# A change to a kernel

A Trainium2 kernel in raw Bass. Each change is traced through the code before it is run; then its result is given, and at the end why.

## The inputs

From the reference program:

~~~python
kernel_name = 'mk_xattn_ffn_d1_seqx_r8_4426e5'
~~~

The reference program's inputs, by name, type and shape:

~~~text
x: float32 [64, 128, 128]
ctx_1024: float32 [64, 120, 128]
mask_BxS2_bf0: bool [64, 120]
L0_xattn_Wq: float32 [128, 128]
L0_xattn_bq: float32 [128]
L0_xattn_Wk: float32 [128, 128]
L0_xattn_bk: float32 [128]
L0_xattn_Wv: float32 [128, 128]
L0_xattn_bv: float32 [128]
L0_xattn_Wo: float32 [128, 128]
L0_xattn_bo: float32 [128]
L0_ffn_Wr: float32 [8, 128]
L0_ffn_W1: float32 [8, 128, 512]
L0_ffn_b1: float32 [8, 512]
L0_ffn_W2: float32 [8, 512, 128]
L0_ffn_b2: float32 [8, 128]
~~~

## The kernel

This version passes the check below. Parts that the changes do not touch are left out, as marked.

~~~python
from contextlib import ExitStack
import concourse.bass as bass
from concourse import mybir
F32 = mybir.dt.float32
F32R = mybir.dt.float32r
U32 = mybir.dt.uint32
I32 = mybir.dt.int32
BF16 = mybir.dt.bfloat16
ALU = mybir.AluOpType
ACT = mybir.ActivationFunctionType
AX = mybir.AxisListType
P = 128
MASKED = -float(2**100)
EPS = 1e-5
class At:
    def __init__(self, pair, parity):
        self.pair, self.parity = pair, parity
# ... lines 18 to 20 left out
    def count(self, each, more=0):
        return self.pair * (2 * each) + (self.parity * each + more)
    def uses(self, each, more=0):
        return self.pair * each + (each + more)
def moe_attention(nc, x, ctx, mask, Wq, bq, Wk, bk, Wv, bv, Wo, bo, Wr, W1, b1, W2, b2, out):
    B, S, D = x.shape
    KL = ctx.shape[1]
    E, _, HID = W1.shape
# ... lines 29 to 35 stand in the diff
    NTOK = B * S
    TN = TB // P
    NT = (2 * NTOK + E * (TB - 1)) // TB
    REGION = NTOK + TB
    SPARE = E * REGION
# ... lines 41 to 44 left out
    N2 = 2 * S
    K2 = 2 * KL
    KW = 256
    with ExitStack() as st:
        sb = lambda name, shape, dt=F32: st.enter_context(nc.sbuf_tensor(name, shape, dt))
        sem = lambda name: st.enter_context(nc.semaphore(name))
        two = lambda name: [sem(f"{name}{k}") for k in range(2)]
        xres = sb("xres", [P, B, D])
        x2s = sb("x2s", [P, N2])
        ctxin = [sb(f"ctxin{k}", [KL, 2, D]) for k in range(2)]
        xn = [sb(f"xn{k}", [P, 2, D]) for k in range(2)]
        rows = [sb(f"rows{k}", [P, 2, 2, ROW]) for k in range(2)]
# ... lines 57 to 67 stand in the diff
        pt_all = [sb(f"pt{k}", [P, J, S]) for k in range(NP)]
        pt = [p[0:KL] for p in pt_all]
        mx = sb("mx", [P, 2, G, J])
        negm = [sb(f"negm{k}", [J * G * 2, 2, S], F32R) for k in range(2)]
        ots = [sb(f"ots{k}", [P, G, S]) for k in range(2)]
# ... lines 73 to 92 stand in the diff
        ident = sb("ident", [P, P])
        wrT = sb("wrT", [P, E])
        wrraw = sb("wrraw", [E, D])
# ... lines 96 to 113 left out
        before = sb("before", [P, E], BF16)
# ... lines 115 to 143 left out
        b1tile = [sb(f"b1tile{k}", [P, HC]) for k in range(2)]
        b2tile = [sb(f"b2tile{k}", [P, 1]) for k in range(2)]
        idt = [sb(f"idt{k}", [P, TN], I32) for k in range(2)]
        idn = [sb(f"idn{k}", [P, TN], I32) for k in range(2)]
# ... lines 148 to 157 stand in the diff
        NY = 4
        wflat = flat(wsp, "p k w n").bitcast(F32).rearrange("p (k b d) -> p k b d", k=NY, b=TN)
        yin = [pt_all, [wflat[:, k] for k in range(NY)]]
        bank = [st.enter_context(nc.psum_tensor(f"bank{k}", [P, 512], F32)) for k in range(8)]
        wide = bank[0:3]
        scores = bank[3:5]
        heads = bank[5]
        small = bank[6:8]
        ysum = (bank[5], bank[7])
# ... lines 167 to 181 stand in the diff
        ot_taken, ott_full, rc_done, on_done = sem("ot_taken"), sem("ott_full"), sem("rc_done"), sem("on_done")
        ont_full, ont_taken, wo_full, x1_done = sem("ont_full"), sem("ont_taken"), sem("wo_full"), sem("x1_done")
        x2t_full, x2t_taken, rl_full, rl_taken = sem("x2t_full"), sem("x2t_taken"), sem("rl_full"), sem("rl_taken")
        top_max, top_sub, top_exp, top_chain, routed = (sem(k) for k in ("top_max", "top_sub", "top_exp", "top_chain", "routed"))
        pos_full, pos_taken, pos_chain, pos_done, hot_done, kept = (
            sem(k) for k in ("pos_full", "pos_taken", "pos_chain", "pos_done", "hot_done", "kept"))
        scat, rows2, ids_done = two("scat"), sem("rows2"), sem("ids_done")
        zrow_done, spare_done, b_in = sem("zrow_done"), sem("spare_done"), sem("b_in")
        wraw_in, wsplit, wsave = sem("wraw_in"), sem("wsplit"), sem("wsave")
        cnt_full, tables, tail_done = sem("cnt_full"), sem("tables"), sem("tail_done")
        x_tile, w1_tile, w2_tile, y_out = two("x_tile"), two("w1_tile"), two("w2_tile"), two("y_out")
        xt_full, xt_hi, xt_lo, id_done, idn_done = (sem(k) for k in ("xt_full", "xt_hi", "xt_lo", "id_done", "idn_done"))
        h_full, h_hi, h_val, h_lo = sem("h_full"), sem("h_hi"), sem("h_val"), sem("h_lo")
# ... lines 195 to 199 left out
        maskd = nc.dram_tensor("maskd", (B, KL), F32R, kind="Internal").ap()
# ... lines 201 to 218 left out
        def alone(eng, semaphore, value):
            if not isinstance(value, int):
                value = eng.to_reg(value)
                eng.wait_ge(ident_done, 2)
            eng.wait_ge(semaphore, value)
# ... lines 224 to 227 left out
        def exists(s, back):
            return s is None or 0 <= s + back < NCH
        block = st.enter_context(nc.Block())
        @block.sync
        def _(sp):
            def load_x(c):
                sp.dma_start(xres[:, bass.ds(c.count(2), 2), :],
                             x[bass.ds(c.count(2), 2), :, :].rearrange("b s d -> s b d")).then_inc(x_in[c.parity], 16)
            load_x(At(0, 0))
# ... lines 237 to 243 stand in the diff
            sp.dma_start(braw[E * HC:E * HC + E, :], b2).then_inc(b_in, 16)
            sp.dma_start(bvb[:, :], bv.rearrange("(a n) -> a n", a=1).to_broadcast([P, D])).then_inc(w_in2, 16)
            sp.dma_start(bob[:, :], bo.rearrange("(a n) -> a n", a=1).to_broadcast([P, D])).then_inc(w_in2, 16)
            def load_ctx(c):
                sp.dma_start(ctxin[c.parity][:, :, :],
                             ctx[bass.ds(c.count(2), 2), :, :].rearrange("b s d -> s b d")).then_inc(ctx_in[c.parity], 16)
# ... lines 250 to 253 left out
            sp.dma_start(maskd.bitcast(F32), maskf[:, :].bitcast(F32)).then_inc(mask_dram, 16)
            sp.wait_ge(mask_dram, 16)
            sp.wait_ge(zrow_done, 2)
            sp.dma_start(xd[SPARE:SPARE + TB, :].rearrange("(p n) w -> p n w", p=P), zrows[:, :, :]).then_inc(spare_done, 16)
            def slot(s, n):
                if n in WSLOTS:
                    e = WSLOTS[n]
                    if e >= 1:
                        sp.wait_ge(wsplit, 2 * e)
# ... lines 263 to 276 stand in the diff
                    load_x(s + 4)
# ... lines 278 to 300 stand in the diff
            slots(sp, slot)
            sp.wait_ge(tables, 1)
            for e in range(E):
                row = sp.value_load(tab_t[0:1, e:e + 1], min_val=0, max_val=SPARE - TB)
                sp.dma_start(xd[bass.ds(row, TB), :].rearrange("(p n) w -> p n w", p=P), zrows[:, :, :]).then_inc(tail_done, 16)
# ... lines 306 to 312 left out
            def step(t, n):
                ahead = range(0, 4) if n == -1 else (3,)
                for d in ahead:
                    if has(n, d - 1):
                        em = expert(t + (d - 1))
                    if has(n, d):
                        f = t + d
                        e = expert(f)
                        row = sp.value_load(tab_r[0:1, bass.ds(f.count(1), 1)], min_val=0, max_val=SPARE)
# ... lines 322 to 348 left out
            def load_y(k, q):
                for i in range(2):
                    sp.dma_start(yin[i][k][:, :, :],
                                 yd[bass.ds(q * TB + i * NTOK, TB), :].rearrange("(b t) d -> t b d", t=P)).then_inc(y_in[k], 16)
# ... lines 353 to 359 left out
        def _(pool):
            g = nc.gpsimd
            g.memset(ident[:, :], 0.0).then_inc(ident_done, 1)
            pool.wait_ge(ident_done, 1)
# ... lines 364 to 371 stand in the diff
            for k in range(2):
                g.memset(vs[k][:, :, :, DH:DH + 1], 1.0).then_inc(vs_zero, 1)
# ... lines 374 to 379 left out
            g.memset(zrows[:, :, D:D + 1].bitcast(I32), NOWHERE).then_inc(zrow_done, 1)
            for k in range(2):
                g.memset(rows[k][:, :, :, D:ROW], 0.0).then_inc(kept, 1)
# ... lines 383 to 388 left out
            def slot(s, n):
                if exists(n, 2):
# ... lines 391 to 394 left out
                    for b in range(2):
                        xb = xres[:, bass.ds(c.count(2, b), 1), :]
                        last = g.tensor_tensor(xb, xb, bob[:, :].rearrange("p (a d) -> p a d", a=1), ALU.add)
                    last.then_inc(xbo_done, 1)
                if exists(n, 2):
# ... lines 400 to 406 stand in the diff
                if n in WSLOTS:
                    e = WSLOTS[n]
# ... lines 409 to 411 left out
                    g.tensor_scalar(wsp[:, 0], hid[:], 1.0, 0.0, ALU.mult, ALU.add).then_inc(wsplit, 1)
                    pool.wait_ge(wsplit, 2 * e + 1)
                    g.tensor_tensor(wsp[:, 1], hid[:], wsp[:, 0], ALU.subtract).then_inc(wsplit, 1)
                if exists(n, -1):
# ... lines 416 to 418 left out
                    g.tensor_scalar(rw[:, :, 1, 0:D], rw[:, :, 0, 0:D], 1.0, 0.0, ALU.mult, ALU.add).then_inc(rows2, 1)
# ... lines 420 to 459 left out
        def _(dve):
            v = nc.vector
            chain = [0]
            def link(ins):
                chain[0] += 1
                ins.then_inc(dve_chain, 1)
                dve.wait_ge(dve_chain, chain[0])
            def put(ins):
                chain[0] += 1
                ins.then_inc(dve_chain, 1)
            def settle():
                dve.wait_ge(dve_chain, chain[0])
            def normalise(m, first):
                s, k = m
                src = small[0][:, :].rearrange("p (h r) -> p h r", h=H)
# ... lines 475 to 481 left out
                v.tensor_tensor(on[:], src[:, :, 0:DH],
                                rden[:].rearrange("p g (j a) -> p (g j) a", a=1).to_broadcast([P, H, DH]),
                                ALU.mult).then_inc(on_done, 1)
            def residual(m):
# ... lines 486 to 488 left out
                xb = xres[:, bass.ds(s.count(2, k), 1), :].rearrange("p a d -> p (a d)")
                v.tensor_tensor(xb, small[1][:, 0:D], xb, ALU.add).then_inc(x1_done, 1)
            def slot(s, n):
# ... lines 492 to 514 stand in the diff
                        return
# ... lines 516 to 530 left out
                def route(k):
                    if not exists(n, -2):
                        return
                    if k == 0:
                        dve.wait_ge(rl_taken, r.count(1, 1))
                        v.tensor_copy(pick[:, :].rearrange("p (b k) -> p b k", b=2), tidx[:, :, 0:2]).then_inc(top_chain, 1)
                    elif k == 1:
                        dve.wait_ge(top_exp, r.count(1, 1))
                        v.tensor_reduce(tsum[:, :], tope[:], op=ALU.add, axis=AX.X).then_inc(top_chain, 1)
                    elif k == 2:
                        dve.wait_ge(top_chain, r.count(6, 2))
                        v.reciprocal(tinv[:, :], tsum[:, :]).then_inc(top_chain, 1)
                    elif k == 3:
                        if exists(n, -3):
                            dve.wait_ge(pos_done, r.count(1))
                        for b in range(2):
                            last = v.tensor_tensor(hot[:, b], pick[:, 2 * b:2 * b + 2].rearrange("p (k a) -> p k a", a=1).to_broadcast([P, 2, E]),
                                                   eidx[:].rearrange("p (a e) -> p a e", a=1).to_broadcast([P, 2, E]), ALU.is_equal)
                        last.then_inc(top_chain, 1)
                    elif k == 4:
                        dve.wait_ge(top_chain, r.count(6, 4))
                        v.tensor_tensor(rows[r.parity][:, :, :, D + 1], tope[:, :, 0:2],
                                        tinv[:].rearrange("p (b a) -> p b a", a=1).to_broadcast([P, 2, 2]),
                                        ALU.mult).then_inc(routed, 1)
                        if exists(n, -3):
                            dve.wait_ge(pos_chain, r.count(3))
                        v.tensor_tensor(taken[:], hot[:, :, 0, :], hot[:, :, 1, :], ALU.add).then_inc(top_chain, 1)
                    else:
                        dve.wait_ge(top_chain, r.count(6, 5))
                        v.tensor_tensor(taken2[:, :], taken[:, 0, :], taken[:, 1, :], ALU.add).then_inc(top_chain, 1)
# ... lines 561 to 592 left out
                def norm_x1():
                    if exists(n, -1):
# ... lines 595 to 598 left out
                        if exists(n, -3):
                            dve.wait_ge(scat[m.parity], m.uses(64, -64))
                        for b in range(2):
                            last = v.tensor_scalar(rows[m.parity][:, b:b + 1, 0, 0:D], xres[:, bass.ds(m.count(2, b), 1), :],
                                                   mv[:, 2 + b, 0:1], ys[1][:, 2 + b:3 + b], ALU.subtract, ALU.mult)
                        last.then_inc(ln2_done, 1)
# ... lines 605 to 616 stand in the diff
                    residual((s, -1))
                route(4)
                todo = []
                if exists(n, 3):
                    f = s + 3
                    dve.wait_ge(x_in[f.parity], f.uses(16))
# ... lines 623 to 634 left out
                route(5)
                if todo:
                    alone(dve, ln_chain, (s + 3).count(LN, 1))
# ... lines 638 to 656 stand in the diff
                        newton(2 * u + 3)
# ... lines 658 to 673 left out
                if exists(n, -1):
# ... lines 675 to 685 left out
                    v.tensor_tensor(topd[:], top[:], top[:, :, 0:1].to_broadcast([P, 2, E]), ALU.subtract).then_inc(top_sub, 1)
# ... lines 687 to 694 stand in the diff
            link(v.memset(stats[:], 1.0))
            dve.wait_ge(ident_done, 2)
# ... lines 697 to 725 stand in the diff
            dve.wait_ge(bo_done, 3)
# ... lines 727 to 741 stand in the diff
            v.tensor_copy(wrT[:, :], small[0][:, 0:E]).then_inc(prep, 1)
            dve.wait_ge(kept, 9)
            put(v.tensor_copy(tri[:, :], trif[:, :]))
# ... lines 745 to 793 left out
            def combine(k, it):
                q = it * NY + k
                dve.wait_ge(y_in[k], it * 32 + 32)
                for i, done in enumerate((fin_a, fin_b)):
# ... lines 798 to 800 left out
                    v.tensor_tensor(xb, yin[i][k][:, :, :], xb, ALU.add).then_inc(done, 1)
            with dve.Fori(0, NQ // NY) as it:
                for k in range(NY):
                    combine(k, it)
# ... lines 805 to 827 stand in the diff
                    if t >= NP or n != 0:
                        act.wait_ge(pv_done, s.count(8, t - NP + 1))
                    a.activation(pt[t % NP][:].rearrange("p j q -> p (j q)"), scores[t % 2][0:KL, :], ACT.Exp,
# ... lines 831 to 839 stand in the diff
                    if t < 7:
# ... lines 841 to 848 stand in the diff
                        if n == -1:
                            act.wait_ge(vs_zero, 4)
                        act.wait_ge(v_full, c.count(1, 1))
                        if n is None or n >= 1:
                            act.wait_ge(pv_done, s.count(8))
                        a.activation(vs[c.parity][:, :, :, 0:DH].rearrange("p b h d -> p (b h) d"),
                                     small[0][0:KL, 0:2 * D].rearrange("p (b h d) -> p (b h) d", b=2, h=H), ACT.Copy).then_inc(v_taken, 1)
                    if t == 2 and exists(n, 2):
                        f = s + 2
                        act.wait_ge(tx_full, f.count(1, 1))
                        if n is None or n >= 0:
                            act.wait_ge(hl_done, s.count(1, 1))
                            act.wait_ge(v_full, s.count(1, 1))
                        a.activation(xcT[f.parity][:, 0:N2 + K2], small[1][:, 0:N2 + K2], ACT.Copy).then_inc(tx_taken, 1)
# ... lines 863 to 893 left out
            def step(t, n):
# ... lines 895 to 897 left out
                for c in range(HC):
                    if has(n, 1):
                        if c == 0:
                            act.wait_ge(w1_tile[f.parity], f.uses(32))
                        bias = b1tile[f.parity][:, c:c + 1]
# ... lines 903 to 910 left out
            with act.Fori(0, NQ) as q:
                act.wait_ge(fin_b, q + 1)
                act.dma_start(out[bass.ds(q * TN, TN), :, :].rearrange("b s d -> s b d"),
                              xres[:, bass.ds(q * TN, TN), :]).then_inc(out_done, 16)
            act.wait_ge(out_done, 16 * NQ)
        @block.tensor
        def _(pe):
            t_ = nc.tensor
            pe.wait_ge(ident_done, 2)
            pe.wait_ge(w_in, 7 * 16)
            pe.wait_ge(b_in, 32)
            t_.transpose(small[0][:, 0:E], wrraw[:, :], ident[0:E, 0:E]).then_inc(wr_T, 1)
            nb = E * (HC + 1)
            t_.transpose(small[0][:, E:E + nb], braw[:, :], ident[0:nb, 0:nb]).then_inc(wr_T, 1)
            pe.wait_ge(w_in2, 32)
# ... lines 926 to 955 stand in the diff
                    pe.wait_ge(nm_split, 2)
                elif n != -1:
                    pe.wait_ge(on_done, (c + -1).count(2))
                for b in range(2):
                    last = t_.matmul(small[0][0:KL, b * D:(b + 1) * D],
                                     xcT[c.parity][:, N2 + b * KL:N2 + (b + 1) * KL], wraw[:, 2, :], start=True, stop=True)
                last.then_inc(v_full, 1)
# ... lines 963 to 967 left out
            def turn_on(s, k):
                pe.wait_ge(on_done, s.count(2, k + 1))
                t_.transpose(small[1][:, 0:S], on[:].rearrange("p h d -> p (h d)"), ident[:, :]).then_inc(ont_full, 1)
# ... lines 971 to 991 stand in the diff
                if g == 0 and not (n == 0 and b == 0):
                    pe.wait_ge(ot_taken, s.count(2, b))
                for j in range(J):
                    last = t_.matmul(heads[R * j:R * j + R, g * S:(g + 1) * S], vs[s.parity][:, b, G * g + j, :],
                                     pt[t % NP][:, j, :], start=True, stop=True, tile_position=(0, R * j))
# ... lines 997 to 1012 stand in the diff
                    turn_on(s, -1)
# ... lines 1014 to 1018 left out
                for t in range(8):
                    if exists(n, 0):
# ... lines 1021 to 1030 stand in the diff
                        pe.wait_ge(ctx_in[f.parity], f.uses(16))
                        if exists(n, -1):
# ... lines 1033 to 1035 left out
                        for b in range(2):
                            t_.transpose(small[1][:, b * S:(b + 1) * S], xn[f.parity][:, b, :], ident[:, :])
# ... lines 1038 to 1046 stand in the diff
                        else:
                            pe.wait_ge(x1_done, s.count(2, 0) if exists(n, -1) else 2 * NCH)
# ... lines 1049 to 1051 left out
                        for b in range(2):
                            dst = small[1][:, 16 + b * E:16 + (b + 1) * E]
# ... lines 1054 to 1070 left out
                    if exists(n, -1) and t == 6:
                        pe.wait_ge(ln2_done, s.count(1))
                        pe.wait_ge(on_done, s.count(2, 1 if exists(n, 0) else 0))
                        for b in range(2):
                            last = t_.transpose(small[0][:, b * S:(b + 1) * S], rows[1 - s.parity][:, b, 0, 0:D], ident[:, :])
                        last.then_inc(x2t_full, 1)
# ... lines 1077 to 1083 stand in the diff
                            pe.wait_ge(on_done, 1)
                        else:
                            pe.wait_ge(x2t_taken, s.count(1))
                        t_.transpose(small[0][0:J * G * 2, 0:S], mx[:].rearrange("p b g j -> p (b g j)"), ident[:, :]).then_inc(nm_full, 1)
# ... lines 1088 to 1169 left out
~~~

## The check

Each version is built for the chip and then run in the instruction-level simulator with its race detector on. The run must end, and the outputs must be finite and agree with the reference within bounds. A version can fail by a data race, a semaphore race, a deadlock, NaN or inf, wrong values, a read of memory that it has not written, or a refusal by the build. The simulator fills memory that was never written with NaN and refuses most reads of bytes that still belong to an earlier tile.

## Change 1, to the kernel above

~~~diff
--- before.py
+++ after.py
@@ -29,7 +29,9 @@
     H, DH = 16, 8
     G, J = 4, 4
     R = 32
-    HI2, MHI, MLO, MSK = 16, 24, 25, 26
+    MSK, MHI, MLO = 96, 100, 104
+    USED = 112
+    UNITS, PROJ = 9, 5
     NCH = B // 2
     HC = HID // P
     TB = 512
@@ -57,11 +59,9 @@
         xcT = [sb(f"xcT{k}", [P, N2 + KW]) for k in range(2)]
         xcTh = [sb(f"xcTh{k}", [P, N2 + KW], F32R) for k in range(2)]
         xcTl = [sb(f"xcTl{k}", [P, N2 + KW], F32R) for k in range(2)]
-        part = [sb(f"part{k}", [P, 2 * N2], F32R) for k in range(2)]
-        qs = [sb(f"qs{k}", [P, 2, G, S], F32R) for k in range(2)]
-        ks = [sb(f"ks{k}", [P, G, K2], F32R) for k in range(2)]
-        qb = [sb(f"qb{k}", [P, 2, G, J, S], F32R) for k in range(2)]
-        kb = [sb(f"kb{k}", [P, G, J, K2], F32R) for k in range(2)]
+        comp = sb("comp", [P, 4, KW], F32R)
+        dense = [sb(f"dense{k}", [P, G, 2, KW], F32R) for k in range(2)]
+        blk = [sb(f"blk{k}", [P, G, J, 2, KW], F32R) for k in range(2)]
         vs_all = [sb(f"vs{k}", [P, 2, H, R]) for k in range(2)]
         vs = [v[0:KL] for v in vs_all]
         NP = 4
@@ -73,20 +73,15 @@
         rden = sb("rden", [P, G, J])
         on = sb("on", [P, H, DH])
         onT = sb("onT", [P, S])
-        wq3 = [sb(f"wq{k}", [P, G, J, R], F32R) for k in ("hi", "lo")]
-        wk3 = [sb(f"wk{k}", [P, G, J, R], F32R) for k in ("hi", "lo")]
-        wst = [o[:].rearrange("p g (j r) -> p g j r", j=J) for o in ots]
+        wq2 = [sb(f"wq{k}", [P, D], F32R) for k in ("hi", "lo")]
+        wk2 = [sb(f"wk{k}", [P, D], F32R) for k in ("hi", "lo")]
         wraw = sb("wraw", [P, 4, D])
-        brow = sb("brow", [3, 2, D])
-        bst = [p[0:3].rearrange("p g (j r) -> p g j r", j=J) for p in pt_all]
-        augw = part[0][0:3, :].rearrange("p (g j r) -> p g j r", g=G, j=J)
-        aug = [sb(f"aug{k}", [P, G, J, R], F32R) for k in "qk"]
-        augx = [sb(f"augx{k}", [P, KW], F32R) for k in range(2)]
+        brow = sb("brow", [2, 2, D])
+        augw = sb("augw", [2, D], F32R)
+        aug = [sb(f"aug{k}", [P, D], F32R) for k in "qk"]
         ones2 = sb("ones2", [P, N2], F32R)
         masku = sb("masku", [B, KL], mask.dtype)
         maskf = sb("maskf", [B, KL], F32R)
-        keep = sb("keep", [3, 1])
-        rowsel = [sb(f"rowsel{k}", [P, 1]) for k in "qk"]
         bvb = sb("bvb", [P, D])
         bvT = sb("bvT", [P, P])
         bob = sb("bob", [P, D])
@@ -148,10 +143,10 @@
         sht = [sb(f"sht{k}", [P, TN]) for k in range(2)]
         shn = [sb(f"shn{k}", [P, TN]) for k in range(2)]
         flat = lambda t, spec: t[:].rearrange(f"{spec} -> p ({spec[2:]})")
-        kflat = [flat(kb[k], "p g j n") for k in range(2)]
+        kflat = [blk[k][:].rearrange("p g j w n -> p (g j w n)") for k in range(2)]
         wtile = [kflat[k][:, 0:4 * HID].rearrange("p (k w n) -> p k w n", k=2, w=2) for k in range(2)]
         xTh, xTl = ([kflat[k][:, 4 * HID + i * TB:4 * HID + (i + 1) * TB] for k in range(2)] for i in range(2))
-        hhl = flat(qb[0], "p b g j q").rearrange("p (k c t) -> p k c t", k=2, c=HC)
+        hhl = kflat[0][:, 4 * HID + 2 * TB:4 * HID + 2 * TB + 2 * HC * TB].rearrange("p (k c t) -> p k c t", k=2, c=HC)
         xrow = [rows[k][:].rearrange("p a b w -> p (a b) w") for k in range(2)]
         yT = flat(ots[0], "p g q")
         yrow = [vs_all[0][:, k].rearrange("p h r -> p (h r)").rearrange("p (n d) -> p n d", n=TN) for k in range(2)]
@@ -167,15 +162,15 @@
         w_in, w_in2 = sem("w_in"), sem("w_in2")
         x_in, ctx_in = two("x_in"), two("ctx_in")
         mask_in, mask_f, mask_dram = sem("mask_in"), sem("mask_f"), sem("mask_dram")
-        mask_row = two("mask_row")
         ident_done, pool_done, bo_done = sem("ident_done"), sem("pool_done"), sem("bo_done")
-        wst_zero, wst_done, wst_hi, vs_zero = sem("wst_zero"), sem("wst_done"), sem("wst_hi"), sem("vs_zero")
+        wst_hi, vs_zero = sem("wst_hi"), sem("vs_zero")
         prep = sem("prep")
         wr_T, prep2 = sem("wr_T"), sem("prep2")
         lnx_done, ln2_done, ln_chain, dve_chain = sem("lnx_done"), sem("ln2_done"), sem("ln_chain"), sem("dve_chain")
         tx_full, tx_taken, hi_done, hl_done, xbo_done = (sem(k) for k in ("tx_full", "tx_taken", "hi_done", "hl_done", "xbo_done"))
-        w_full, w_part, w_free = sem("w_full"), sem("w_part"), sem("w_free")
-        qblk, kblk, mrow = two("qblk"), two("kblk"), two("mrow")
+        w_full, w_free = sem("w_full"), sem("w_free")
+        comp_hi, comp_lo, drow_set = sem("comp_hi"), sem("comp_lo"), sem("drow_set")
+        drow, blks, mrow = two("drow"), two("blks"), two("mrow")
         v_full, v_taken = sem("v_full"), sem("v_taken")
         mx_done, nm_full, nm_split = sem("mx_done"), sem("nm_full"), sem("nm_split")
         b_full, exp_done, pv_done = sem("b_full"), sem("exp_done"), sem("pv_done")
@@ -237,7 +232,7 @@
             for k, w in enumerate((Wq, Wk, Wv, Wo)):
                 sp.dma_start(wraw[:, k, :], w).then_inc(w_in, 16)
             for k, b in enumerate((bq, bk)):
-                sp.dma_start(brow[:, k, :], b.rearrange("(a n) -> a n", a=1).to_broadcast([3, D])).then_inc(w_in, 16)
+                sp.dma_start(brow[:, k, :], b.rearrange("(a n) -> a n", a=1).to_broadcast([2, D])).then_inc(w_in, 16)
             sp.dma_start(wrraw[:, :], Wr).then_inc(w_in, 16)
             sp.dma_start(masku[:, :], mask).then_inc(mask_in, 16)
             sp.dma_start(braw[0:E * HC, :], b1.rearrange("e (c p) -> (e c) p", p=P)).then_inc(b_in, 16)
@@ -263,14 +258,6 @@
                     sp.dma_start(hid[:, 0, :], W1[e]).then_inc(wraw_in, 16)
                     sp.dma_start(hid[:, 1, :].rearrange("p (c n) -> p c n", c=HC),
                                  W2[e].rearrange("(c p) n -> p c n", p=P)).then_inc(wraw_in, 16)
-                if exists(n, 2):
-                    c = s + 2
-                    if n is None or n >= 0:
-                        sp.wait_ge(w_full, s.count(12, 4))
-                    if n is not None and n < 0:
-                        sp.wait_ge(prep, 1)
-                    sp.dma_start(augx[c.parity][2:3, 0:K2].bitcast(F32).rearrange("a (b k) -> a b k", b=2),
-                                 maskd.bitcast(F32)[bass.ds(c.count(2), 2), :].rearrange("(a b) k -> a b k", a=1)).then_inc(mask_row[c.parity], 16)
                 if exists(n, 4):
                     if exists(n, 2):
                         sp.wait_ge(lnx_done, s.count(1, 3))
@@ -278,23 +265,34 @@
                 if exists(n, 3) and (n is None or n >= -1):
                     sp.wait_ge(tx_full, s.count(1, 2))
                     load_ctx(s + 3)
+                if exists(n, 2):
+                    c = s + 2
+                    k = c.parity
+                    if n is None or n >= 0:
+                        sp.wait_ge(b_full, s.count(8, 8))
+                    else:
+                        sp.wait_ge(drow_set, 4)
+                    sp.dma_start(dense[k][MSK:MSK + J, :, 1, 0:K2].bitcast(F32),
+                                 maskd.bitcast(F32)[bass.ds(c.count(2), 2), :].rearrange("(a c b) k -> a c (b k)", a=1, c=1)
+                                 .to_broadcast([J, G, K2])).then_inc(drow[k], 16)
+                    sp.wait_ge(comp_lo, c.count(1, 1))
+                    for part, src in enumerate((comp[:, 1:4:2, :], comp[:, 1:3, :], comp[:, 0:4:3, :])):
+                        for g in range(G):
+                            sp.dma_start(dense[k][R * part:R * part + R, g].bitcast(F32),
+                                         src[R * g:R * g + R].bitcast(F32)).then_inc(drow[k], 16)
+                    sp.wait_ge(drow[k], c.uses(16 * (1 + 3 * G)))
+                    if n is not None and n < 0:
+                        sp.wait_ge(pool_done, 2)
+                    for j in range(J):
+                        sp.dma_start(blk[k][j:USED:J, :, j].bitcast(F32).rearrange("p g w n -> p g (w n)"),
+                                     dense[k][j:USED:J].bitcast(F32).rearrange("p g w n -> p g (w n)")).then_inc(blks[k], 16)
                 if exists(n, 1):
                     c = s + 1
-                    for ready, dense, blocks, done in ((2, ks, kb, kblk), (4, qs, qb, qblk)):
-                        sp.wait_ge(w_free, c.count(12, ready))
-                        if n is not None and n < 1:
-                            sp.wait_ge(pool_done, 4)
-                        for j in range(J):
-                            src, dst = (x[c.parity][R * j:R * j + R] for x in (dense, blocks))
-                            if blocks is qb:
-                                src, dst = src.rearrange("p b g q -> p (b g) q"), dst.rearrange("p b g j q -> p (b g) j q")
-                            sp.dma_start(dst[:, :, j, :].bitcast(F32), src.bitcast(F32)).then_inc(done[c.parity], 16)
                     sp.wait_ge(nm_split, c.count(2, 2))
-                    sp.wait_ge(qblk[c.parity], c.uses(64))
-                    for half in range(2):
-                        row = MHI + half
-                        sp.dma_start(qb[c.parity][row:row + 1].rearrange("a b g j q -> a (b g j) q").bitcast(F32),
-                                     negm[c.parity][:, half, :].bitcast(F32)).then_inc(mrow[c.parity], 16)
+                    for half, row in enumerate((MHI, MLO)):
+                        for b in range(2):
+                            sp.dma_start(blk[c.parity][row:row + 1, :, :, 0, b * S:(b + 1) * S].bitcast(F32).rearrange("a g j q -> a (g j) q"),
+                                         negm[c.parity][b * G * J:(b + 1) * G * J, half, :].bitcast(F32)).then_inc(mrow[c.parity], 16)
                 if n in WSLOTS:
                     sp.wait_ge(wsplit, 2 * (WSLOTS[n] + 1))
                     sp.dma_start(wd[WSLOTS[n]].bitcast(F32), wsp[:].rearrange("p k w n -> p (k w n)").bitcast(F32)).then_inc(wsave, 16)
@@ -364,8 +362,7 @@
             g.affine_select(out=ident[:, :], in_=ident[:, :], compare_op=ALU.not_equal, fill=1.0, base=0,
                             pattern=[[-1, P]], channel_multiplier=1).then_inc(ident_done, 1)
             for k in range(2):
-                g.memset(kb[k][:, :, :, :].bitcast(F32), 0.0).then_inc(pool_done, 1)
-                g.memset(qb[k][:].bitcast(F32), 0.0).then_inc(pool_done, 1)
+                g.memset(blk[k][:].bitcast(F32), 0.0).then_inc(pool_done, 1)
             for k in range(2):
                 g.memset(vs[k][:], 0.0).then_inc(vs_zero, 1)
             pool.wait_ge(vs_zero, 2)
@@ -400,7 +397,7 @@
                     k = c.parity
                     pool.wait_ge(tx_taken, c.count(1, 1))
                     if n is None or n >= 0:
-                        alone(pool, w_full, s.count(12, 4))
+                        alone(pool, w_full, s.count(UNITS, 1))
                     g.tensor_scalar(xcTh[k][:, :], xcT[k][:, :], 1.0, 0.0, ALU.mult, ALU.add).then_inc(hi_done, 1)
                     alone(pool, hi_done, c.count(1, 1))
                     g.tensor_tensor(xcTl[k][:, :], xcT[k][:, :], xcTh[k][:, :], ALU.subtract).then_inc(hl_done, 1)
@@ -492,23 +489,18 @@
                 c = s + 1
                 k = c.parity
                 LN = 14
-                if exists(n, 1) and (n is None or n >= 1):
-                    dve.wait_ge(b_full, s.count(8))
-                    dve.wait_ge(pv_done, s.count(8))
-                def unsplit(u):
-                    dve.wait_ge(w_part, c.count(4, u + 1))
-                    gs = slice(2 * (u % 2), 2 * (u % 2) + 2)
-                    if u < 2:
-                        views = ks[k][:, gs, :], *(w[:, 0:2 * KW].rearrange("p (g n) -> p g n", g=2)[:, :, 0:K2]
-                                                   for w in (wide[u % 3], part[u % 2]))
-                    else:
-                        views = qs[k][:, :, gs, :], *(w[:, 0:2 * N2].rearrange("p (g b q) -> p b g q", g=2, b=2)
-                                                      for w in (wide[u % 3], part[u % 2]))
-                    v.tensor_tensor(*views, ALU.subtract).then_inc(w_free, 1)
+                def lower_qk():
+                    if not exists(n, 2):
+                        return
+                    f = s + 2
+                    dve.wait_ge(comp_hi, f.count(1, 1))
+                    v.tensor_tensor(comp[:, 0:4:2, :], wide[PROJ % 3][:, :].rearrange("p (w n) -> p w n", w=2),
+                                    comp[:, 1:4:2, :], ALU.subtract).then_inc(comp_lo, 1)
                 def best(u):
                     b, gg = divmod(u, G)
-                    dve.wait_ge(w_full, c.count(12, 5 + u))
-                    v.tensor_reduce(mx[:, b, gg, :], wide[(4 + u) % 3][:, 0:J * KL].rearrange("p (j k) -> p j k", j=J),
+                    i = u + (u >= PROJ)
+                    dve.wait_ge(w_full, c.count(UNITS, u + 2 + (u >= PROJ and exists(n, 2))))
+                    v.tensor_reduce(mx[:, b, gg, :], wide[i % 3][:, 0:J * KL].rearrange("p (j k) -> p j k", j=J),
                                     op=ALU.max, axis=AX.X).then_inc(w_free, 1)
                 def newton(k):
                     if not todo:
@@ -605,12 +597,7 @@
                 if exists(n, -1):
                     normalise((s, -1), False)
                 route(0)
-                if exists(n, 1):
-                    unsplit(0)
-                    route(1)
-                    unsplit(1)
-                else:
-                    route(1)
+                route(1)
                 route(2)
                 route(3)
                 if exists(n, -1):
@@ -638,19 +625,17 @@
                     for b, src in todo:
                         last = v.bn_aggr(mv[:, b, :], stats[:, b, :])
                     last.then_inc(ln_chain, 1)
-                if exists(n, 1):
-                    unsplit(2)
                 if todo:
                     dve.wait_ge(ln_chain, (s + 3).count(LN, 2))
                     v.tensor_scalar(ve[:, :], mv[:, :, 1], EPS, None, ALU.add).then_inc(ln_chain, 1)
-                if exists(n, 1):
-                    unsplit(3)
                 newton(0)
                 newton(1)
                 newton(2)
                 if exists(n, 1) and (n is None or n >= 0):
                     dve.wait_ge(nm_full, c.count(1))
                 for u in range(8):
+                    if u == PROJ:
+                        lower_qk()
                     if exists(n, 1):
                         best(u)
                     if u < 4:
@@ -687,8 +672,6 @@
                 position(2)
                 norm_x()
                 position(3)
-            v.memset(wst[0][:], 0.0)
-            v.memset(wst[1][:], 0.0).then_inc(wst_zero, 1)
             put(v.memset(mv[:], 1.0))
             for k in range(2):
                 put(v.memset(xcT[k][:, N2 + K2:N2 + KW], 0.0))
@@ -697,29 +680,18 @@
             slot(At(-2, 1), -3)
             dve.wait_ge(mask_in, 16)
             v.tensor_copy(maskf[:, :], masku[:, :]).then_inc(mask_f, 1)
-            for k in range(4):
-                put(v.memset(bst[k][:], 0.0))
             put(v.memset(ones2[:].bitcast(F32), 0.0))
             for k in range(2):
-                put(v.memset(augx[k][:].bitcast(F32), 0.0))
                 put(v.memset(aug[k][:].bitcast(F32), 0.0))
             settle()
             put(v.memset(ones2[0:2, :].bitcast(F32), 1.0))
             for k in range(2):
-                put(v.memset(augx[k][0:3, :].bitcast(F32), 1.0))
-            put(v.memset(bst[2][:, :, :, MSK:MSK + 1], MASKED))
-            put(v.memset(bst[0][:, :, :, MSK:MSK + 1], 1.0))
-            put(v.memset(bst[1][:, :, :, MHI:MLO + 1], 1.0))
-            dve.wait_ge(ident_done, 2)
-            idv = ident[:, :].rearrange("p (j r) -> p j r", j=J)
-            for k, r0 in ((0, 16), (1, 8)):
-                put(v.tensor_reduce(rowsel[k][:, :], idv[:, :, r0:r0 + 8], op=ALU.add, axis=AX.XY))
+                put(v.memset(dense[k][MSK:P, :, 0].bitcast(F32), 0.0))
+                v.memset(dense[k][MSK:P, :, 1].bitcast(F32), 1.0).then_inc(drow_set, 1)
+            settle()
+            for k in range(2):
+                v.memset(dense[k][MSK:MSK + J, :, 0].bitcast(F32), MASKED).then_inc(drow_set, 1)
             dve.wait_ge(w_in, 7 * 16)
-            link(v.tensor_scalar(keep[:, :], ident[0:3, 2:3], -1.0, 1.0, ALU.mult, ALU.add))
-            for k in range(2):
-                bsrc = brow[:, k, :].rearrange("a (g j d) -> a (g j) d", g=G, j=J)
-                for c in range(3):
-                    put(v.tensor_copy(bst[k][:].rearrange("a g j r -> a (g j) r")[:, :, 8 * c:8 * c + 8], bsrc))
             dve.wait_ge(bo_done, 1)
             v.tensor_copy(bvT[:, :], bank[3][:, 0:P]).then_inc(bo_done, 1)
             dve.wait_ge(w_in2, 32)
@@ -727,15 +699,15 @@
             v.tensor_tensor(bob[:, :], bank[4][:, 0:D], bob[:, :], ALU.add).then_inc(bo_done, 1)
             settle()
             for k in range(2):
-                link(v.tensor_scalar(bst[k][:], bst[k][:], keep[:, 0:1], None, ALU.mult))
-                if k == 1:
-                    link(v.scalar_tensor_tensor(bst[3][:], bst[2][:], ident[0:3, 2:3], bst[1][:], ALU.mult, ALU.add))
-                src = bst[3] if k == 1 else bst[0]
-                link(v.tensor_scalar(augw[:], src[:], ident[0:3, 1:2], None, ALU.mult))
-                link(v.tensor_tensor(aug[k][0:3], src[:], augw[:], ALU.subtract))
-            for k, halves in enumerate((wk3, wq3)):
+                src = brow[:, k, :].rearrange("a (g j d) -> a g d j", g=G, j=J)
+                shaped = lambda t: t.rearrange("a (g d j) -> a g d j", g=G, j=J)
+                link(v.tensor_scalar(shaped(augw[:, :]), src, ident[0:2, 1:2], None, ALU.mult))
+                link(v.tensor_tensor(shaped(aug[k][0:2, :]), src, shaped(augw[:, :]), ALU.subtract))
+            for k, (raw, halves) in enumerate(((1, wk2), (0, wq2))):
                 dve.wait_ge(wst_hi, k + 1)
-                put(v.tensor_tensor(halves[1][:], wst[k][:], halves[0][:], ALU.subtract))
+                src = wraw[:, raw, :].rearrange("p (g j d) -> p g d j", g=G, j=J)
+                hi, lo = (w[:, :].rearrange("p (g d j) -> p g d j", g=G, j=J) for w in halves)
+                put(v.tensor_tensor(lo, src, hi, ALU.subtract))
             dve.wait_ge(wr_T, 2)
             put(v.tensor_copy(bsb[:, :, 0:HC], small[0][:, E:E + E * HC].rearrange("p (e c) -> p e c", e=E)))
             put(v.tensor_copy(bsb[:, :, HC:HC + 1], small[0][:, E + E * HC:2 * E + E * HC].rearrange("p (e a) -> p e a", a=1)))
@@ -805,23 +777,18 @@
         @block.scalar
         def _(act):
             a = nc.scalar
-            act.wait_ge(wst_zero, 1)
             act.wait_ge(w_in, 7 * 16)
-            for k, (raw, halves) in enumerate(((1, wk3), (0, wq3))):
-                wsrc = wraw[:, raw, :].rearrange("p (h d) -> p h d", h=H)
-                for c in range(3):
-                    a.activation(wst[k][:].rearrange("p g j r -> p (g j) r")[:, :, 8 * c:8 * c + 8], wsrc, ACT.Copy).then_inc(wst_done, 1)
-                act.wait_ge(wst_done, 3 * k + 3)
-                a.activation(halves[0][:], wst[k][:], ACT.Copy).then_inc(wst_hi, 1)
-            def halve(c, u, n):
-                if n == -1 and u == 0:
-                    act.wait_ge(prep, 1)
-                act.wait_ge(w_full, c.count(12, u + 1))
-                if u >= 2:
-                    act.wait_ge(w_free, c.count(12, u - 1))
-                width, used = ((KW, K2), (N2, N2))[u // 2]
-                dst, src = (w[:, 0:2 * width].rearrange("p (g n) -> p g n", g=2)[:, :, 0:used] for w in (part[u % 2], wide[u % 3]))
-                a.activation(dst, src, ACT.Identity, scale=rowsel[1 - u // 2][:, 0:1]).then_inc(w_part, 1)
+            for raw, halves in ((1, wk2), (0, wq2)):
+                a.activation(halves[0][:, :].rearrange("p (g d j) -> p g d j", g=G, j=J),
+                             wraw[:, raw, :].rearrange("p (g j d) -> p g d j", g=G, j=J), ACT.Copy).then_inc(wst_hi, 1)
+            def upper_qk(s, n):
+                f = s + 2
+                if n == -2:
+                    act.wait_ge(w_full, 1)
+                else:
+                    act.wait_ge(w_full, (s + 1).count(UNITS, PROJ + 2))
+                    act.wait_ge(drow[1 - f.parity], (s + 1).uses(16 * (1 + 3 * G)))
+                a.activation(comp[:, 1:4:2, :], wide[PROJ % 3][:, :].rearrange("p (w n) -> p w n", w=2), ACT.Copy).then_inc(comp_hi, 1)
             def exponentials(s, t, n):
                 if exists(n, 0):
                     act.wait_ge(b_full, s.count(8, t + 1))
@@ -831,9 +798,6 @@
                                  scale=SCALE).then_inc(exp_done, 1)
             def slot(s, n):
                 c = s + 1
-                if exists(n, 1):
-                    halve(c, 0, n)
-                    halve(c, 1, n)
                 if exists(n, -1):
                     take_on(s, -1)
                 for t in range(8):
@@ -841,8 +805,8 @@
                         exponentials(s, t, n)
                     if t == 6:
                         exponentials(s, 7, n)
-                    if t in (1, 2) and exists(n, 1):
-                        halve(c, t + 1, n)
+                    if t == 4 and exists(n, 2):
+                        upper_qk(s, n)
                     if t == 4 and exists(n, 0):
                         take_heads(s, 0, n)
                     if t == 2 and exists(n, 1):
@@ -926,30 +890,32 @@
             t_.transpose(bank[3][:, 0:P], bvb[:, :], ident[:, :]).then_inc(bo_done, 1)
             pe.wait_ge(bo_done, 2)
             t_.matmul(bank[4][:, 0:D], bvT[:, :], wraw[:, 3, :], start=True, stop=True).then_inc(bo_done, 1)
-            def project(c, u, n):
-                k = c.parity
-                halves, cols, am = (((wk3, slice(N2, N2 + KW), aug[1]), (wq3, slice(0, N2), aug[0]))[u // 2])
-                width = (KW, N2)[u // 2]
-                if n == -1 and u == 0:
+            def unit_free(s, i, n):
+                if i >= 3:
+                    if i - 3 != PROJ:
+                        pe.wait_ge(w_free, (s + 1).count(2 * G, i - 2 - (i - 3 > PROJ)))
+                    elif exists(n, 2):
+                        pe.wait_ge(comp_lo, s.count(1, 3))
+                    else:
+                        pe.wait_ge(w_free, (s + 1).count(2 * G, i - 5))
+                elif n != -1:
+                    pe.wait_ge(w_free, s.count(2 * G, i + 6))
+                elif i == PROJ % 3:
+                    pe.wait_ge(comp_lo, 1)
+            def project(s, n):
+                f = s + 2
+                k = f.parity
+                if n == -2:
                     pe.wait_ge(prep, 1)
-                if n != -1:
-                    pe.wait_ge(w_free, c.count(12, u - 2))
-                elif u == 3:
-                    pe.wait_ge(w_free, 1)
-                if u == 0:
-                    pe.wait_ge(hl_done, c.count(1, 1))
-                    pe.wait_ge(mask_row[k], c.uses(16))
-                for gg in range(2):
-                    g = 2 * (u % 2) + gg
-                    dst = wide[u % 3][:, gg * width:(gg + 1) * width]
-                    hi, lo = (w[:, g].rearrange("p j r -> p (j r)") for w in halves)
-                    t_.matmul(dst, hi, xcTh[k][:, cols], start=True, stop=False)
-                    t_.matmul(dst, hi, xcTl[k][:, cols], start=False, stop=False)
-                    t_.matmul(dst, lo, xcTh[k][:, cols], start=False, stop=False)
-                    if u < 2:
-                        last = t_.matmul(dst, am[:, g].rearrange("p j r -> p (j r)"), augx[k][:, :], start=False, stop=True)
-                    else:
-                        last = t_.matmul(dst, am[:, g].rearrange("p j r -> p (j r)"), ones2[:, :], start=False, stop=True)
+                else:
+                    unit_free(s, PROJ, n)
+                pe.wait_ge(hl_done, f.count(1, 1))
+                for (hi, lo), cols, bias in ((wq2, slice(0, N2), aug[0]), (wk2, slice(N2, N2 + KW), aug[1])):
+                    dst = wide[PROJ % 3][:, cols]
+                    t_.matmul(dst, hi[:, :], xcTh[k][:, cols], start=True, stop=False)
+                    t_.matmul(dst, hi[:, :], xcTl[k][:, cols], start=False, stop=False)
+                    t_.matmul(dst, lo[:, :], xcTh[k][:, cols], start=False, stop=False)
+                    last = t_.matmul(dst, bias[:, :], ones2[:, :], start=False, stop=True)
                 last.then_inc(w_full, 1)
             def values(c, n):
                 if n == 0:
@@ -971,21 +937,23 @@
             def project_out(s, k):
                 pe.wait_ge(ont_taken, s.count(2, k + 1))
                 t_.matmul(small[1][:, 0:D], onT[:, :], wraw[:, 3, :], start=True, stop=True).then_inc(wo_full, 1)
-            def by_query(c, u, n):
+            def by_query(s, u, n):
+                c = s + 1
                 b, g = divmod(u, G)
+                i = u + (u >= PROJ)
                 if u == 0:
-                    pe.wait_ge(kblk[c.parity], c.uses(64))
-                pe.wait_ge(w_free, c.count(12, 4 + max(u - 2, 0)))
-                t_.matmul(wide[(4 + u) % 3][:, 0:J * KL].rearrange("p (j k) -> p j k", j=J), qs[c.parity][:, b, g, :],
-                          kb[c.parity][:, g, :, b * KL:(b + 1) * KL], start=True, stop=True).then_inc(w_full, 1)
+                    pe.wait_ge(blks[c.parity], c.uses(64))
+                unit_free(s, i, n)
+                t_.matmul(wide[i % 3][:, 0:J * KL].rearrange("p (j k) -> p j k", j=J), dense[c.parity][:, g, 0, b * S:(b + 1) * S],
+                          blk[c.parity][:, g, :, 1, b * KL:(b + 1) * KL], start=True, stop=True).then_inc(w_full, 1)
             def by_key(s, t, n):
                 b, g = divmod(t, G)
                 if t == 0:
-                    pe.wait_ge(mrow[s.parity], s.uses(32))
+                    pe.wait_ge(mrow[s.parity], s.uses(64))
                 if n != 0 or t >= 2:
                     pe.wait_ge(exp_done, s.count(8, t - 1))
-                t_.matmul(scores[t % 2][0:KL, :].rearrange("p (j q) -> p j q", j=J), ks[s.parity][:, g, b * KL:(b + 1) * KL],
-                          qb[s.parity][:, b, g, :, :], start=True, stop=True).then_inc(b_full, 1)
+                t_.matmul(scores[t % 2][0:KL, :].rearrange("p (j q) -> p j q", j=J), dense[s.parity][:, g, 1, b * KL:(b + 1) * KL],
+                          blk[s.parity][:, g, :, 0, b * S:(b + 1) * S], start=True, stop=True).then_inc(b_full, 1)
             def weigh(s, t, n):
                 b, g = divmod(t, G)
                 pe.wait_ge(exp_done, s.count(8, t + 1))
@@ -997,16 +965,12 @@
                 last.then_inc(pv_done, 1)
             def slot(s, n):
                 c = s + 1
-                if exists(n, 1):
-                    project(c, 0, n)
                 if exists(n, -1):
                     if n == NCH:
                         pe.wait_ge(x2t_taken, NCH - 1)
                     else:
                         pe.wait_ge(nm_split, s.count(2, 2))
                     turn_heads(s, -1)
-                if exists(n, 1):
-                    project(c, 1, n)
                 if exists(n, -1):
                     if exists(n, -2):
                         pe.wait_ge(rl_taken, s.count(1, -1))
@@ -1021,10 +985,8 @@
                         weigh(s, t, n)
                         if t < 6:
                             by_key(s, t + 2, n)
-                    if exists(n, 1) and t in (0, 1):
-                        project(c, t + 2, n)
-                        if t == 1:
-                            values(c, n)
+                    if exists(n, 1) and t == 1:
+                        values(c, n)
                     if exists(n, 2) and t == 1:
                         f = s + 2
                         pe.wait_ge(lnx_done, f.count(1, 1))
@@ -1038,9 +1000,11 @@
                         for b in range(2):
                             last = t_.transpose(small[1][:, N2 + b * KL:N2 + (b + 1) * KL], ctxin[f.parity][:, b, :], ident[0:KL, 0:KL])
                         last.then_inc(tx_full, 1)
-                    if exists(n, 1) and 2 <= t < 6:
-                        by_query(c, 2 * t - 4, n)
-                        by_query(c, 2 * t - 3, n)
+                    if exists(n, 1) and t >= 2:
+                        for u in ((0, 1), (2, 3), (4,), (5, 6), (7,), ())[t - 2]:
+                            by_query(s, u, n)
+                    if exists(n, 2) and t == 4:
+                        project(s, n)
                     if exists(n, -2) and t == 2:
                         if exists(n, 2):
                             pe.wait_ge(tx_taken, s.count(1, 3))
@@ -1077,7 +1041,7 @@
                     if exists(n, 0) and t == 6:
                         project_out(s, 0)
                     if exists(n, 1) and t == 7:
-                        pe.wait_ge(w_free, c.count(12, 12))
+                        pe.wait_ge(w_free, c.count(8, 8))
                         if n == -1:
                             pe.wait_ge(v_taken, 1)
                         elif n == 0:
~~~

### Trace

1. Hunks, in order.
- Constants: MSK, MHI, MLO = 96, 100, 104; USED 112; UNITS 9; PROJ 5.
- Buffers: `part/qs/ks/qb/kb` become `comp`, `dense[2]`, `blk[2]`.
- Weights: `wq2/wk2`, `augw`, `aug` become [.., D]; `wst`, `bst`, `augx`, `rowsel`, `keep` go.
- FFN aliases: `kflat`, `hhl` now lie in `blk`.
- Semaphores: `comp_hi`, `comp_lo`, `drow_set`, `drow`, `blks` come in; `mask_row`, `w_part`, `qblk`, `kblk`, `wst_*` go.
- SP: bias broadcast to 2 rows; mask, comp→dense, dense→blk and negm DMAs.
- Pool: `blk` memsets; the xcTh guard.
- DVE: `lower_qk` replaces `unsplit`; `best` recounted; prelude rewritten.
- ACT: `upper_qk` replaces `halve`.
- PE: `unit_free`, one `project` for s+2 at t==4, `by_query` respread, `c.count(8, 8)`.

2. Layout. Weight columns are `(g d j)`, so projected partition = 32g+4d+j and j is partition mod 4. `wide[2]` is q in 0:256 and k in 256:512. `comp[:, 1:4:2]` takes q hi in 1 and k hi in 3; `comp[:, 0:4:2]` takes q lo in 0 and k lo in 2. The parts `1:4:2`, `1:3`, `0:4:3` give (qhi,khi), (qhi,klo), (qlo,khi). Are these the three products wanted? Yes, on partitions 0-31, 32-63 and 64-95.

3. Extra rows. `dense[96:100,:,0]` is MASKED and `dense[96:100,:,1]` the mask. `blk[j:112:4,:,j]` copies row 96+j only into block j, so each j receives MASKED*mask exactly once, in both products. Rows 100 up: dense w=0 is 0, w=1 is 1. Does row 100, copied into block j=0, spoil anything? In `by_query` its dense value is 0; in `by_key` its blk w=0 is overwritten by negm for all (g,j). Row 104 does the same for the low half. Rows 101-103 and 105-111 have blk w=0 equal to 0. Rows 112-127 of `blk` stay zero from Pool. The values agree.

4. Bias. `ident[0:2, 1:2]` is (0,1): `augw` row 0 is 0 and row 1 is rounded b. `aug` row 0 = rounded b, row 1 = b minus that. `ones2[0:2]` is 1, and the other rows of both are zero. The sum is b, and the link() chain orders it. The permuted views have three free dims; the Trainium skill's Vector operand page gives a two-tensor instruction three 3-D patterns, so these fit.

5. First writers. `drow_set` gets 2 increments from the w=1 memsets and 2 from MASKED; the w=0 zeros are settled between. SP waits 4 for n<0. `blk` has two memsets, and `pool_done, 2` is waited before the first expansion. `comp` is written before `comp_lo`. All 256 columns of dense rows 0-95 arrive from comp, since xcT's padding is zeroed. No NaN source appears.

6. `w_full` counts. Slot -2: project(0) gives 1. Slot -1: queries 0-4 give 2-6, project(1) 7, queries 5-7 8-10. `best(0)` with c=0 waits 0+2=2; `best(5)` waits 5+2+1=8; `best(7)` waits 10. Middle slot, c=4: start 37, `best(0)` waits 38, `upper_qk` waits 36+7=43, which is the sixth unit. Last querying slot n=NCH-2 has no project: `best(5)` waits 9(NCH-1)+7, and start +1 plus six queries is the same.

7. `w_free` and banks. Does every bank reuse wait for its reader? i=0,1,2 wait s.count(8, 6/7/8), the readers of units 6, 7, 8 of the previous slot. i=3,4,5 wait 1,2,3; i=6 waits 4; i=7 waits 5. i=8 reuses bank 2 after project and waits comp_lo s+3, chunk s+2's value. Without a project it waits 3, unit 2's reader. At n=-1, i=2 waits comp_lo 1. ACT reads bank 2 before DVE through `comp_hi`. Closed, PSUM bank conflict included.

8. DMA counts. drow: 1+12 transfers, 208 per use, waited at 16*(1+3*G)=208. blks: 4*16=64. mrow: 2 halves by 2 b, 64, waited at uses(64). The skill's DMA page says only the full count means all landed; each wait is for the full total.

9. Overwrites. `comp`: ACT waits drow of chunk s+1 before writing chunk s+2, so SP's reads have landed; DVE's half follows `comp_hi`. `dense[k]` and `blk[k]` for s+2: SP waits `b_full` s.count(8, 8), the last by_key of s on PE, which had waited blks and mrow of s. The negm rows for c follow nm_split, itself behind PE's blks wait. `xcTh[k]`: Pool waits w_full 9s+1, beyond project(s) at 9(s-1)+7.

10. Removed waits. `project(c,0)` used to make PE wait hl_done c before `values` and the tx transposes. PE now meets hl_done c in slot n-1, earlier still. DVE's unsplit gave it tx_full of chunk s+1 before `norm_x`; now `lower_qk`'s comp_hi gives chunk s+2, and norm_x stands after the loop. pt and ots lose their staging use, so exp's unguarded first writes meet nothing old. DVE's ident_done wait survives above the prelude.

11. Deadlock. PE t=4: weigh(4) needs exp 5, which ACT issues before `upper_qk`. project needs w_free 3, which DVE's best(2) gives, and hl_done(s+2), which Pool gives after the ACT copy at t=2. DVE at u=5 waits comp_hi; PE has issued queries 0-4 and project by then. SP slot n first issues load_ctx(s+3), before its b_full and comp_lo waits. Query 7 moves from t=5 to t=6. Does a PE wait at t=5 need DVE work after best(7)? The printed t=6 waits (ln2_done, on_done) come after query 7; lines 1054 to 1070, which may hold t=5 waits, are left out.

12. FFN aliases. `hhl` ends at 4*HID+2*TB+2*HC*TB floats. The old kb, qb sizes suggest HID 512 (HC 4): 2048+1024+4096=7168 of 8192. blk's last reader is now by_key, later than kb's; SP's tile loads follow `tables`, which needs the routing of every token. Space: blk, dense and comp take 84 KiB against 81.5 before, offset by about 10 KiB from the narrower wq, wk and aug and the dropped augx; no growth.

13. Engine legality. The partition-strided slices are DMA operands stepping on dim 0 only; DVE's new memsets start at 96. The two start=True groups in one bank run one after the other, so the first is finished when its bits clear.

14. Weighing: no fault is found in the printed lines. The riskiest new access is the rewrite of single-buffered `comp`, closed by `act.wait_ge(drow[1 - f.parity], ...)`. The residual doubt is the unseen order around t=5. The forecast is a pass.

Verdict before the run: it passes the check (chance of passing: 73 in 100).

### Result

The version deadlocked.

~~~text
DeadlockException: Deadlock detected!
simulate(): machine quiescent with 35 timeline(s) still parked — deadlock:
  core 0 I-133: parked on SemWait { wait: SyncWait { sync_type: semaphore, id: 142, ant_name: Some("b_full"), wait_mode: sem_ge_imm, wait_value: Some(8), wait_reg: None }, receive_overhead_ns: 0 }
  core 0 I-1371: parked on SemWait { wait: SyncWait { sync_type: semaphore, id: 117, ant_name: Some("lnx_done"), wait_mode: sem_ge_imm, wait_value: Some(4), wait_reg: None }, receive_overhead_ns: 35 }
  core 0 I-2202: parked on SemWait { wait: SyncWait { sync_type: semaphore, id: 146, ant_name: Some("ott_full"), wait_mode: sem_ge_imm, wait_value: Some(1), wait_reg: None }, receive_overhead_ns: 7 }
[cut]
~~~

## Trying a fix

The message shows three waits: `b_full` 8 is SP's `s.count(8, 8)` in slot 0, while `lnx_done` 4 and `ott_full` 1 are likely Pool and DVE, both needing that slot to advance. The cycle runs between ACT and PE at t=4. PE's `weigh(4)` has b=1, g=0 and waits `ot_taken` 1, which `take_heads(s, 0, n)` gives. The added `upper_qk(s, n)` stands ahead of that call and waits `w_full` 9+7=16. Its sixth unit is `project`, which PE issues only after `weigh(4)`. PE has issued by_key 0-5, so `b_full` stays at 6. A repair can release the heads before waiting for the projection. Swapping the two ACT calls does so; moving `project` before `weigh(4)` would alter the unit order around query 4.

~~~diff
--- before.py
+++ after.py
@@ -806,8 +806,8 @@
                     if t == 6:
                         exponentials(s, 7, n)
+                    if t == 4 and exists(n, 0):
+                        take_heads(s, 0, n)
                     if t == 4 and exists(n, 2):
                         upper_qk(s, n)
-                    if t == 4 and exists(n, 0):
-                        take_heads(s, 0, n)
                     if t == 2 and exists(n, 1):
                         if n == -1:
~~~

In slot 0 `take_heads` needs only weighs 0-3, already issued, so `ot_taken` frees `weigh(4)`, then `project`, then `upper_qk`. Every count and the order of `w_full` and `comp_hi` stay. The remaining risk is a second wait in the left-out lines, such as DVE's `ott_full` standing against query 7, or a race in the later slots that never ran. Query 6's need for `best(4)` matches the old query 7's, which favours a pass. Chance of passing: 83 in 100.

The patched version passed the check.

The run confirms that this swap clears the deadlock and that no second fault shows in the check; the patched version was not run on a chip. It cures the cycle with the same waits and counts. It gives up only having `upper_qk` ahead of the head copy on ACT. That `take_heads` gives `ot_taken` and needs only weighs 0-3 was a guess at its left-out body, as was the risk over DVE's `ott_full`.

## Why change 1 failed

The deciding rule is each engine's program order in the code: ACT cannot reach a later call while an earlier wait stands. Before the change, the `w_full` waits of `halve` were for projections that PE issued ahead of `weigh(4)`. A chip would be expected to hang too: the Trainium skill's hang-debugging page names unsatisfiable semaphore waits as a hang (not run).

The trace in hindsight. Step 11 went wrong in its deadlock check. Its sentence "weigh(4) needs exp 5, which ACT issues before `upper_qk`" holds, but it took the exponentials as the only thing `weigh(4)` needs from ACT, and passed over `if g == 0 and not (n == 0 and b == 0):` with its `pe.wait_ge(ot_taken, s.count(2, b))`. Its "PE has issued queries 0-4 and project by then" is therefore false for slot 0, where PE stops ahead of `project`. The ACT hunk printed `upper_qk` directly above `take_heads`, both under t == 4, so listing both waits would have pointed to the cycle before the run.

Step 14 put the residual doubt at t=5, but the fault lies at t=4, and both waits stand in printed lines. Step 1 is wrong in a detail that does not matter here: of the `wst_*` semaphores, `wst_zero` and `wst_done` go, but `wst_hi` stays. The counts of step 6 hold; the order around them was missed.

To carry over. When a wait for a later unit is moved into an in-order engine's slot, list every wait the producer engine meets before that unit, and check that none needs, directly or through another engine, an increment this engine issues after the new wait.
